# A change to a kernel

A Trainium2 kernel in raw Bass. Each change is traced through the code before it is run; then its result is given, and at the end why.

## The inputs

From the reference program:

~~~python
kernel_name = 'mk_gps_d2_gnn_r16_8a53b7'
~~~

The reference program's inputs, by name, type and shape:

~~~text
x: float32 [625, 768]
src: int32 [20000]
dst: int32 [20000]
L0_gnn_W1: float32 [768, 768]
L0_gnn_b1: float32 [768]
L0_gnn_W2: float32 [768, 768]
L0_gnn_b2: float32 [768]
L0_mix_w_map: float32 [2304, 768]
L0_mix_g_k: float32 [64]
L0_mix_b_k: float32 [64]
L0_mix_g_v: float32 [64]
L0_mix_b_v: float32 [64]
L0_mix_w_out: float32 [768, 768]
L0_mix_b_out: float32 [768]
L0_ffn_gate_w: float32 [8, 768]
L0_ffn_w1: float32 [8, 768, 192]
L0_ffn_b1: float32 [8, 192]
L0_ffn_w2: float32 [8, 192, 768]
L0_ffn_b2: float32 [8, 768]
L1_gnn_W1: float32 [1024, 768]
L1_gnn_att_src1: float32 [8, 128]
L1_gnn_att_dst1: float32 [8, 128]
L1_gnn_b1: float32 [1024]
L1_gnn_W2: float32 [768, 1024]
L1_gnn_att_src2: float32 [1, 768]
L1_gnn_att_dst2: float32 [1, 768]
L1_gnn_b2: float32 [768]
L1_mix_w_qkv: float32 [768, 2304]
L1_mix_w_proj: float32 [768, 768]
L1_mix_b_proj: float32 [768]
L1_ffn_Wr: float32 [8, 768]
L1_ffn_W1: float32 [8, 3072, 768]
L1_ffn_b1: float32 [8, 3072]
L1_ffn_W2: float32 [8, 768, 3072]
L1_ffn_b2: float32 [8, 768]
L1_ffn_sW1: float32 [3072, 768]
L1_ffn_sb1: float32 [3072]
L1_ffn_sW2: float32 [768, 3072]
L1_ffn_sb2: float32 [768]
~~~

## The kernel

This version passes the check below. Parts that the changes do not touch are left out, as marked.

~~~python
# ... lines 1 to 4 stand in the diff
F32R = mybir.dt.float32r
F16 = mybir.dt.float16
BF16 = mybir.dt.bfloat16
U16 = mybir.dt.uint16
I32 = mybir.dt.int32
U32 = mybir.dt.uint32
ACT = mybir.ActivationFunctionType
ALU = mybir.AluOpType
AX_X = mybir.AxisListType.X
P = 128
T = 625
TT = (T + P - 1) // P
TP = TT * P
LAST = T - (TT - 1) * P
SIZES = [P] * (TT - 1) + [LAST]
D = 768
KD = D // P
HALF = D // 2
# ... lines 23 to 38 left out
GW = 2 * P
# ... lines 40 to 53 left out
LN_EPS = 1e-5
SLOPE = 0.2
SPANS = [(0, 320), (320, 306)]
DEPTH = 4
HOT = 7
ALL = slice(None)
class Signal:
    def __init__(self, semaphore):
        self.semaphore, self.n, self.base = semaphore, 0, 0
    def one(self):
        self.n += 1
        return self.semaphore, 1
    def dma(self):
        self.n += 16
        return self.semaphore, 16
    def now(self):
        return self.semaphore, self.n
    def mark(self):
# ... lines 72 to 77 stand in the diff
    def next(self, evicted):
        i = self.k % len(self.banks)
        self.k += 1
        if self.until[i] is not None:
            self.pe.wait_ge(*self.until[i])
        self.until[i] = evicted
        return self.banks[i]
# ... lines 85 to 87 left out
def tok(t):
    return slice(t * P, (t + 1) * P)
def at(pair, *index):
    return pair[0].__getitem__(index), pair[1].__getitem__(index)
# ... lines 92 to 94 left out
def program(nc, ins, out, slots_dram, ctx):
    pe, act, dve, pool, sp = nc.tensor, nc.scalar, nc.vector, nc.gpsimd, nc.sync
    def sb(name, shape, dt=F32, scope=None):
        return (scope or ctx).enter_context(nc.sbuf_tensor(name, shape, dt))
    def pair(name, shape, scope=None):
        return sb(name + "_hi", shape, F32R, scope), sb(name + "_lo", shape, F32R, scope)
    signals = {}
    def sig(name):
        if name not in signals:
            signals[name] = Signal(ctx.enter_context(nc.semaphore(name)))
        return signals[name]
    def sigs(*names):
        found = [sig(n) for n in names]
        for s in found:
            s.mark()
        return found
    def stage_end(*ended):
        for engine in (act, dve, pool, sp):
            for s in ended:
                engine.wait_ge(*s.now())
    psum = [ctx.enter_context(nc.psum_tensor(f"bank{i}", [P, 512], F32)) for i in range(8)]
    ring = Ring(pe, psum)
    dve_own, act_own, pool_own = sig("vector_own"), sig("scalar_own"), sig("pool_own")
    def own_step(instruction):
        instruction.then_inc(*dve_own.one())
        dve.wait_ge(*dve_own.now())
# ... lines 121 to 184 left out
    weight_read = {}
# ... lines 186 to 222 left out
    def weights_hi(i):
        for n in split_after(i):
            weight_hi(n)
    def weights_lo(i):
        e0 = place["ffn1_w1", 0, 0]
        for n in split_after(i) if i < e0 else [i + 2] if i > e0 else []:
            weight_lo(n)
# ... lines 230 to 238 left out
    def product(dst, terms, first=True, last=True):
        terms = list(terms)
        for n, (a, b) in enumerate(terms):
            end = mm3(dst, a, b, first and n == 0, last and n == len(terms) - 1)
        return end
    def product_exact_a(dst, terms):
        terms = list(terms)
# ... lines 246 to 249 left out
    def upper(p, src):
        return act.activation(p[0], src, ACT.Copy)
    def lower(p, src):
        return dve.tensor_tensor(p[1], src, p[0].bitcast(F32), ALU.subtract)
    def spread_row(src, n):
        return src.rearrange("(a n) -> a n", a=1).broadcast_to([P, n])
    ident = sb("identity", [P, P])
# ... lines 257 to 260 left out
    xT = pair("xT", [P, KD, TP])
    with ExitStack() as scope:
        count_f32 = sb("edge_terms", [P, TT * TP // 2], F32, scope)
    count = sb("edge_count", [P, TT, TP], U16)
    bias0 = sb("bias_row", [P, D])
    expert_number = sb("expert_by_load", [P, E], I32)
    stats = sb("ln_stats", [P, TT, 2, 6])
    moments = sb("ln_moments", [P, TT, 2])
    rstd = sb("ln_rstd", [P, TT])
# ... lines 270 to 291 left out
        for a0, n in parts_of_16(LAST):
# ... lines 293 to 304 left out
    def layer_norm(xn, *x_ready, scalar_meanwhile=None, vector_meanwhile=None):
        var, std, normed, turned, xT_hi, xT_lo = sigs("ln_variance", "ln_deviation", "ln_normed", "xT_turned", "xT_hi", "xT_lo")
# ... lines 307 to 329 left out
        def scalar():
# ... lines 331 to 334 left out
            for t in range(TT):
                for c in range(2):
                    act.wait_ge(*turned.at(2 * t + c + 1))
                    upper(part(t, c), banks[2 * t + c][:, 0:3 * P].rearrange("p (k n) -> p k n", k=3)).then_inc(*xT_hi.one())
        def tensor():
            pe.wait_ge(constants.semaphore, 2)
            for t in range(TT):
                pe.wait_ge(*normed.at(t + 1))
                for c in range(2):
                    bank = ring.next(xT_lo.at(2 * t + c + 1))
                    banks.append(bank)
                    for k in range(3):
                        end = pe.transpose(bank[:, k * P:(k + 1) * P], xn[:, t, (3 * c + k) * P:(3 * c + k + 1) * P], ident[:, :])
                    end.then_inc(*turned.one())
        def part(t, c):
            return at(xT, ALL, slice(3 * c, 3 * c + 3), tok(t))
        banks = []
        tensor()
# ... lines 353 to 358 stand in the diff
            if n > 0:
                sp.wait_ge(*row_added.at(TT * n))
            sp.dma_start(bias0[:, :], spread_row(ins[name], D)).then_inc(*row_in.dma())
# ... lines 362 to 368 left out
    def counting_attention():
        c0 = place["mix0_kv", 0]
# ... lines 371 to 376 left out
        scope = ExitStack()
        kv = sb("mix0_kv", [P, 2, TT, HALF], F32, scope)
        KV = 3
        with ExitStack() as lent:
            xn = sb("xn0", [P, TT, D], F32, lent)
# ... lines 382 to 463 left out
        def tensor():
# ... lines 465 to 473 left out
            def per_head(grp):
                pk, pv = (2 * grp) % KV, (2 * grp + 1) % KV
                pe.wait_ge(*kv_lo.at(2 * grp + 2))
                for pr in range(3):
                    cols = slice(pr * P, (pr + 1) * P)
# ... lines 479 to 611 left out
        def vector():
# ... lines 613 to 683 left out
            def project(i, beside):
                dve.wait_ge(*(xT_ready if i == 0 else out_added.now()))
                for c in range(2):
                    cols = slice(c * HALF, (c + 1) * HALF)
# ... lines 688 to 727 left out
        xT_ready = layer_norm(xn, x_in.now(), scalar_meanwhile=first_weights_hi, vector_meanwhile=first_weights_lo)
        for until in ring.until[3:8]:
            pe.wait_ge(*until)
        ring.banks, ring.until, ring.k = psum[0:3], ring.until[0:3], 0
# ... lines 732 to 736 left out
        ring.banks, ring.until, ring.k = psum, ring.until + [packed.now()] * 5, 0
# ... lines 738 to 740 left out
    xT_ready = counting_attention()
    def graph_convolutions(xT_ready):
        c0 = place["gnn0_w1", 0]
        (looped, adj_hi, adj_lo, deg_full, deg_root, deg_inv, h_full, h_hi, h_lo, z_full, z_relu, z_hi, z_lo, y_full, y_added, b1_in) = sigs(
            "loops_added", "adj_hi", "adj_lo", "degree_full", "degree_root", "degree_inverse", "node_full", "node_hi", "node_lo",
            "hidden_full", "hidden_acted", "hidden_hi", "hidden_lo", "sum_full", "sum_added", "hidden_bias_landed")
        scope = ExitStack()
# ... lines 748 to 751 left out
        loops = sb("counts_with_loops", [P, TT, TP], F32, scope)
        deg_row = sb("deg_row", [P, TP], F32, scope)
        deg_col = sb("deg_col", [P, TT], F32, scope)
        h_banks, deg_banks, z_banks, y_banks = [], [], [], []
        rows = ("gnn0_b2", "mix0_b")
# ... lines 757 to 763 left out
        def tensor():
            def node(layer, n):
                c, t = divmod(n, TT)
                w = weight(f"gnn0_w{layer}", c)
                bank = ring.next(h_lo.at(2 * TT * (layer - 1) + n + 1))
                h_banks.append(bank)
                product(bank[:, 0:HALF], [(at(xT, ALL, k, tok(t)), at(w, ALL, k, ALL)) for k in range(KD)]).then_inc(*h_full.one())
            pe.wait_ge(*xT_ready)
            for n in range(4):
                node(1, n)
            pe.wait_ge(*adj_lo.at(1))
            pe.wait_ge(*ones_made.now())
            for i, (a0, n) in enumerate(((0, 320), (320, 320))):
                bank = ring.next(deg_root.at(i + 1))
                deg_banks.append(bank)
                product_exact_a(bank[:, 0:n], [(ones[:, :], at(adj, ALL, k, slice(a0, a0 + n))) for k in range(TT)]).then_inc(*deg_full.one())
            for t in range(TT):
                bank = ring.next(deg_root.at(2 + t + 1))
                deg_banks.append(bank)
                for k in range(TT):
                    pe.matmul(bank[:, 0:2], adj[0][:, k, tok(t)], ones[:, 0:2], start=(k == 0), stop=False)
                    end = pe.matmul(bank[:, 0:2], adj[1][:, k, tok(t)], ones[:, 0:2], start=False, stop=(k == TT - 1))
                end.then_inc(*deg_full.one())
            for n in range(4, 2 * TT):
                node(1, n)
            pe.wait_ge(*h_lo.at(2 * TT))
            pe.wait_ge(*adj_lo.at(1 + TT))
            for m in range(KD):
                for s, (a0, n) in enumerate(SPANS):
                    bank = ring.next(z_relu.at(2 * m + s + 1))
                    z_banks.append(bank)
                    product(bank[:, 0:n], [(at(h, ALL, k, slice(m * P, (m + 1) * P)), at(adj, ALL, k, slice(a0, a0 + n)))
                                           for k in range(TT)]).then_inc(*z_full.one())
            pe.wait_ge(*z_lo.at(2 * KD))
# ... lines 798 to 809 stand in the diff
                i = 2 * TT * (layer - 1) + n
                act.wait_ge(*h_full.at(i + 1))
                upper(at(h, ALL, t, slice(c * HALF, (c + 1) * HALF)), h_banks[i][:, 0:HALF]).then_inc(*h_hi.one())
                if t == TT - 1:
                    weight_read[c0 + 2 * (layer - 1) + c] = h_full.at(i + 1)
                    weights_hi(c0 + 2 * (layer - 1) + c)
            act.wait_ge(*looped.at(TT))
            upper(at(adj, ALL, ALL, ALL), loops[:, :, :]).then_inc(*adj_hi.one())
# ... lines 818 to 820 left out
            for i, (a0, n) in enumerate(((0, 320), (320, 320))):
                act.wait_ge(*deg_full.at(i + 1))
                act.activation(deg_row[:, a0:a0 + n], deg_banks[i][:, 0:n], ACT.Sqrt).then_inc(*deg_root.one())
            for t in range(TT):
                act.wait_ge(*deg_full.at(2 + t + 1))
                act.activation(deg_col[:, t:t + 1], deg_banks[2 + t][:, 0:1], ACT.Sqrt).then_inc(*deg_root.one())
            for t in range(TT):
                act.wait_ge(*looped.at(TT + t + 1))
                upper(at(adj, ALL, t, ALL), loops[:, t, :]).then_inc(*adj_hi.one())
# ... lines 830 to 832 left out
            for m in range(KD):
                for s, (a0, n) in enumerate(SPANS):
# ... lines 835 to 839 left out
                    act.activation(tmp, z_banks[i][:, 0:n], ACT.Relu, bias=bcol[:, m:m + 1]).then_inc(*z_relu.one())
                    act.wait_ge(*z_relu.now())
# ... lines 842 to 847 stand in the diff
                i = 2 * TT * (layer - 1) + n
                dve.wait_ge(*h_hi.at(i + 1))
                lower(at(h, ALL, t, slice(c * HALF, (c + 1) * HALF)), h_banks[i][:, 0:HALF]).then_inc(*h_lo.one())
                if t == TT - 1:
                    weights_lo(c0 + 2 * (layer - 1) + c)
            dve.tensor_copy(loops[:, :, :], count[:, :, :]).then_inc(*dve_own.one())
            dve.wait_ge(*dve_own.now())
            for t in range(TT):
                dve.tensor_tensor(loops[:, t, tok(t)], loops[:, t, tok(t)], ident[:, :], ALU.add).then_inc(*looped.one())
            dve.wait_ge(*adj_hi.at(1))
            lower(at(adj, ALL, ALL, ALL), loops[:, :, :]).then_inc(*adj_lo.one())
# ... lines 859 to 862 left out
            dve.reciprocal(deg_row[:, :], deg_row[:, :]).then_inc(*dve_own.one())
            dve.wait_ge(*deg_root.at(2 + TT))
            dve.reciprocal(deg_col[:, :], deg_col[:, :]).then_inc(*dve_own.one())
            dve.wait_ge(*dve_own.now())
            for t in range(TT):
                dve.scalar_tensor_tensor(loops[:, t, :], loops[:, t, :], deg_col[:, t:t + 1], deg_row[:, :],
                                         ALU.mult, ALU.mult).then_inc(*looped.one())
                dve.wait_ge(*adj_hi.at(1 + t + 1))
                lower(at(adj, ALL, t, ALL), loops[:, t, :]).then_inc(*adj_lo.one())
                node(1, 4 + t)
            node(1, 9)
            rows_add(rows)
            for i in range(2 * KD):
                m, (a0, n) = i // 2, SPANS[i % 2]
                dve.wait_ge(*z_hi.at(i + 1))
                lower(at(xT, ALL, m, slice(a0, a0 + n)), z_tmp[:, i % 2, 0:n]).then_inc(*z_lo.one())
# ... lines 879 to 898 stand in the diff
        iota8_i = sb("expert_number_int", [P, TT, E], I32, scope)
# ... lines 900 to 902 left out
        stage_end(numbered)
# ... lines 904 to 908 left out
    def router_memory(name, scope):
        gate = sb(name + "_gate", [P, KD, E], F32, scope)
        gp = pair(name + "_gate", [P, KD, E], scope)
        gT = pair(name + "_gatesT", [E, TP], scope)
# ... lines 913 to 936 left out
    def gates_tensor(gates, banks):
        pe.wait_ge(*gates_made.at(1))
        for t in range(TT):
            bank = ring.next(gT_lo_made.at(t + 1))
            banks.append(bank)
            pe.transpose(bank[0:E, 0:P], gates[:, 0, t, :], ident[:, :]).then_inc(*gates_turned.one())
    def gates_scalar(gT, banks):
        for t in range(TT):
            act.wait_ge(*gates_turned.at(t + 1))
            upper(at(gT, ALL, tok(t)), banks[t][0:E, 0:P]).then_inc(*gT_hi_made.one())
    def gates_vector(gT, banks):
# ... lines 948 to 954 stand in the diff
            "softmax_shifted", "softmax_exp", "selector_filled", "selector_made", "hidden_bias_landed", "expert_b2_landed", "expert_b2_hi", "expert_b2_lo",
            "hidden_full", "gate_rows_full", "hidden_acted", "hidden_gated", "hidden_hi", "hidden_lo", "sum_full", "sum_added",
            "count_float", "count_turned", "count_kept", "counts_unpacked", "edges_counted")
        scope = ExitStack()
        p = sb("ffn0_p", [P, TT, E], F32, scope)
        m = sb("ffn0_m", [P, 2, TT], F32, scope)
        gate, gp, gT, best, number, hot, work, rest, gates = router_memory("ffn0", scope)
# ... lines 962 to 965 left out
        b2p = pair("ffn0_b2", [E, D], scope)
        HK = KH0 // 2
        hT_hi = sb("ffn0_hT_hi", [P, HK, TP], F32R, scope)
        with ExitStack() as whole_scope:
            acted = sb("ffn0_acted", [P, HK, TP], F32, whole_scope)
        hT = (hT_hi, sb("ffn0_hT_lo", [P, HK, TP], F32R, scope))
        logit_rows = sb("ffn0_logits_of_experts", [E, TP], F32, scope)
        count_f = sb("count_float", [P, TT, TP], F32, scope)
# ... lines 974 to 979 stand in the diff
        def sync():
# ... lines 981 to 984 left out
        def gpsimd():
            for t in range(TT):
                pool.tensor_copy(count_f[:, t, :], count[:, t, :]).then_inc(*count_f_made.one())
# ... lines 988 to 994 left out
            for t in range(TT):
# ... lines 996 to 1007 stand in the diff
                    product(bank[0:E, 0:n], [(at(gp, ALL, k, ALL), at(xT, ALL, k, slice(a0, a0 + n))) for k in range(KD)]).then_inc(*logits_full.one())
            def logits_turned():
# ... lines 1010 to 1012 left out
                for t in range(TT):
                    end = pe.transpose(bank[:, t * E:(t + 1) * E], logit_rows[:, tok(t)], ident[0:E, 0:E])
                end.then_inc(*logits_full.one())
            def counts_turned():
                pe.wait_ge(*count_f_made.at(TT))
                for t in range(TT):
                    for k0, kn in PARTS:
                        bank = ring.next(count_kept.at(len(count_banks) + 1))
                        count_banks.append(bank)
                        for k in range(kn):
                            end = pe.transpose(bank[:, k * P:(k + 1) * P], count_f[:, k0 + k, tok(t)], ident[:, :])
                        end.then_inc(*count_turned.one())
# ... lines 1025 to 1031 stand in the diff
                product(bank[:, 0:n], [(at(w, ALL, k, slice(mm * P, (mm + 1) * P)), at(xT, ALL, k, span)) for k in range(KD)]).then_inc(*hid_full.one())
            def picked(i):
                hid, _, span, n = unit(i)
                bank = ring.next(gated.at(i + 1))
# ... lines 1036 to 1046 stand in the diff
            gates_tensor(gates, gate_banks)
            hidden(6)
# ... lines 1049 to 1052 left out
            for kh in range(2):
                for i in range(max(EARLY, 12 * kh), 12 * (kh + 1)):
                    hidden(i)
# ... lines 1056 to 1072 stand in the diff
                act.wait_ge(*hid_full.at(i + 1))
                if i >= 12:
                    act.wait_ge(*y_full.at(2 * TT))
                act.activation(acted[:, k, span], hid_banks[i][:, 0:n], ACT.Gelu, bias=b1[:, hid:hid + 1]).then_inc(*gelu.one())
            def hidden_upper(i):
                _, k, span, _ = unit(i)
                act.wait_ge(*gated.at(i + 1))
                upper(at(hT, ALL, k, span), acted[:, k, span]).then_inc(*h_hi.one())
            act.wait_ge(*gate_in.at(16))
            upper(at(gp, ALL, ALL, ALL), gate[:, :, :]).then_inc(*gate_hi.one())
# ... lines 1083 to 1097 stand in the diff
            act.wait_ge(*b2_in.at(16))
            upper(at(b2p, ALL, ALL), b2[:, :]).then_inc(*b2_hi.one())
            hidden(5)
            act.wait_ge(*count_f_made.at(TT))
            for i in range(2 * TT):
                t, (k0, kn) = i // 2, PARTS[i % 2]
                act.wait_ge(*count_turned.at(i + 1))
                act.activation(count[:, t, k0 * P:(k0 + kn) * P], count_banks[i][:, 0:kn * P], ACT.Copy).then_inc(*count_kept.one())
# ... lines 1106 to 1111 left out
            for kh in range(2):
                for i in range(max(EARLY, 12 * kh), 12 * (kh + 1)):
                    hidden(i)
                    hidden_upper(i)
                    if i % 6 == 5:
# ... lines 1117 to 1125 stand in the diff
                dve.wait_ge(*gelu.at(i + 1))
                dve.wait_ge(*pick_full.at(i + 1))
                dve.tensor_tensor(acted[:, k, span], acted[:, k, span], pick_banks[i][:, 0:n], ALU.mult).then_inc(*gated.one())
                dve.wait_ge(*gated.now())
                dve.wait_ge(*h_hi.at(i + 1))
                lower(at(hT, ALL, k, span), acted[:, k, span]).then_inc(*h_lo.one())
            dve.wait_ge(*gate_hi.at(1))
            lower(at(gp, ALL, ALL, ALL), gate[:, :, :]).then_inc(*gate_lo.one())
            dve.wait_ge(*logits_kept.at(3))
            own_step(dve.tensor_reduce(m[:, 0, :], p[:, :, :], AX_X, ALU.max))
            dve.tensor_tensor(p[:, :, :], p[:, :, :], over_e(m[:, 0, :]), ALU.subtract).then_inc(*soft_low.one())
# ... lines 1137 to 1148 left out
            lower(at(b2p, ALL, ALL), b2[:, :]).then_inc(*b2_lo.one())
            gates_vector(gT, gate_banks)
            weights_lo(c0)
            dve.wait_ge(*x_ready)
            for kh in range(2):
                for i in range(12 * kh, 12 * (kh + 1)):
# ... lines 1155 to 1191 stand in the diff
            "attended_full", "attended", "attended_turned", "attended_hi", "attended_lo", "sum_full", "sum_added",
            "pads_blank", "pads_hi")
        scope = ExitStack()
        DO = DH + 1
# ... lines 1196 to 1201 left out
        WORK = 3
# ... lines 1203 to 1207 left out
        ROWS = [P] * (TT - 1) + [LAST + 1]
# ... lines 1209 to 1212 left out
        def sync():
            sp.wait_ge(*x_ready)
            sp.dma_start(bias0[:, :], spread_row(ins["mix1_b"], D)).then_inc(*row_in.dma())
            sp.dma_start(outs[:, 0, :], spread_row(ins["gat_b2"], D)).then_inc(*row_in.dma())
            weights_load(c0 + 8 + DEPTH - 1)
# ... lines 1218 to 1225 stand in the diff
            def keys(grp):
                keys_or_values(2 * grp, lambda t: elu_made.at(KEYS[grp] + t + 1))
# ... lines 1228 to 1292 left out
        def scalar():
            def elu(j, bank, wide, dst, dst_free=None):
                part = work[:, j % WORK, 0:wide]
# ... lines 1296 to 1321 left out
            def per_head(grp):
                for n in range(3 * grp, 3 * grp + 3):
                    act.wait_ge(*heads_full.at(n + 1))
                    for h in range(2):
                        blk = slice(h * DH, (h + 1) * DH)
                        cols = slice(h * DO, (h + 1) * DO)
                        upper(at(att, blk, n, cols), head_banks[n][blk, cols]).then_inc(*att_hi.one())
            def turned(t):
# ... lines 1330 to 1333 left out
                for g in range(2):
                    act.wait_ge(*o_turned.at(2 * t + g + 1))
                    upper(at(outT, ALL, t % 2, slice(3 * g, 3 * g + 3), slice(0, n)),
# ... lines 1337 to 1339 left out
                act.activation(half[:, :, :], blank, ACT.Copy).then_inc(*pads_hi.one())
            act.activation(vp[0][:, :, :, DH], ones_f[:, 0:TT * HG].rearrange("p (t h) -> p t h", t=TT), ACT.Copy).then_inc(*pads_hi.one())
# ... lines 1342 to 1347 stand in the diff
            weight_read[c0 + 1] = kv_full.at(2 * TT)
            weights_hi(c0 + 1)
            queries(0)
            per_head(0)
            weight_read[c0 + 2] = q_full.at(6)
            weights_hi(c0 + 2)
# ... lines 1354 to 1370 left out
        def vector():
            def elu(j, bank, wide, dst):
                part = work[:, j % WORK, 0:wide]
# ... lines 1374 to 1391 left out
            def per_head(grp):
                for n in range(3 * grp, 3 * grp + 3):
                    for h in range(2):
                        blk = slice(h * DH, (h + 1) * DH)
                        cols = slice(h * DO, (h + 1) * DO)
# ... lines 1397 to 1405 left out
            def attend(t):
                n = ROWS[t]
                for g in range(2):
# ... lines 1409 to 1413 left out
                    dve.tensor_tensor(outs[0:n, t % 2, g * HALF:(g + 1) * HALF].rearrange("p (h d) -> p h d", d=DH), by_head[:, :, 0:DH],
                                      inverse[0:n, g, :].unsqueeze(2).broadcast_to([n, HG, DH]), ALU.mult).then_inc(*o_ready.one())
                    dve.wait_ge(*o_ready.now())
            def turned(t):
# ... lines 1418 to 1422 left out
            def project(t, c):
                n = ROWS[t]
                cols = slice(c * HALF, (c + 1) * HALF)
                dve.wait_ge(*row_added.at(1 + TT))
                dve.wait_ge(*out_full.at(2 * t + c + 1))
                dve.tensor_tensor(x[0:n, t, cols], x[0:n, t, cols], out_banks[2 * t + c][0:n, 0:HALF], ALU.add).then_inc(*out_added.one())
# ... lines 1429 to 1434 stand in the diff
            weights_lo(c0 + 1)
            queries(0)
            per_head(0)
            weights_lo(c0 + 2)
            keys(1)
            weights_lo(c0 + 3)
# ... lines 1441 to 1448 left out
            for t in range(TT):
# ... lines 1450 to 1452 left out
                if t + 1 < TT:
                    turned(t + 1)
                if t == 2:
# ... lines 1456 to 1461 stand in the diff
        stage_end(out_added, out_full, o_full, o_lo, o_hi, row_added)
        scope.close()
# ... lines 1464 to 1470 stand in the diff
                 "att_rows_landed", "node_full", "node_hi", "node_lo", "scored", "score_turned", "score_hi", "score_lo", "rows_full", "rows_kept",
                 "edge_acted", "edge_made", "edge_exp", "edge_scaled", "ex_turned", "ex_hi", "ex_lo", "hidden_full", "hidden_acted", "hidden_hi", "hidden_lo",
                 "gat_y_full", "gat_y_added", "scored2", "h2_hi", "h2_lo", "sum_full", "sum_added")
        (x_kept, x_back, b1_in, pick_filled, pick_made, log_made, terms_made, edges_known,
         att_in, h_full, h_hi, h_lo, scored, score_turned, score_hi, score_lo, rows_full, rows_kept,
         e_acted, e_made, e_exp, e_scaled, ex_turned, ex_hi, ex_lo, z_full, z_relu, z_hi, z_lo,
         y_full, y_added, scored2, h2_hi, h2_lo, o_full, o_added) = sigs(*names)
# ... lines 1478 to 1503 left out
        free = KD * GW
# ... lines 1505 to 1508 left out
        h_banks, turn_banks, row_banks, ex_banks, z_banks, y_banks, o_banks = [], [], [], [], [], [], []
# ... lines 1510 to 1543 left out
        def sync():
            sp.dma_start(b1[:, :], ins["gat_b1"]).then_inc(*b1_in.dma())
            for grp in range(4):
                cols = slice(grp * GW, (grp + 1) * GW)
# ... lines 1548 to 1565 left out
        def gpsimd():
# ... lines 1567 to 1575 left out
            def terms(u, grp, h, t):
# ... lines 1577 to 1921 left out
        sync()
# ... lines 1923 to 1929 stand in the diff
        (xn_stored, b1_in, b1s_in, pad_made, pad_hi, pad_lo, sh_full, sh_relu, sh_hi, sh_lo, shy_full, x_added, best_apart, best_exp,
         before_filled, before_made, number_made, chosen_sum, chosen_cut, chosen_made, rank_full, rank_kept, b2_in, b2_hi, b2_lo,
         gate_b2_full, total_full, total_kept, rows_by_rank, ordered, b1_ordered, overflow_known, gates_by_load, gates_stored, slot_hot, slot_hot_used, tokens_known, gathered0, gathered1,
         r_full, r_part, r_sum, r_hi, r_lo, chunk_done, y_part, y_sum, y_turned, y_kept, rows_added0, rows_added1, row_gates_kept, out_stored) = sigs(
# ... lines 1934 to 1963 left out
        slot_bank, y_banks, yT_banks = psum[7], psum[4:8], psum[2:8]
        HALVES = [(0, TP // 2), (TP // 2, TP // 2)]
        Y_OUT = {(0, 0): (0, 1), (0, 1): (2, 3), (0, 2): (4,), (1, 0): (5,)}
        xT_ready = layer_norm(token_rows, x_ready)
        xn_ready, xn_turned = sig("ln_normed").now(), sig("xT_turned").now()
        turned, xe_hi, xe_lo = sigs("xT_turned", "xT_hi", "xT_lo")
        slot_bank_free = ring.until[7]
        ring.banks, ring.until, ring.k = psum[0:7], ring.until[0:7], 0
        scope = ExitStack()
        gate, gp, gT, best, e_number, hot, work, rest, gates = router_memory("ffn1", scope)
        logits = sb("ffn1_logits", [P, TT, E], F32, scope)
        b2p = pair("ffn1_b2", [E, D], scope)
# ... lines 1976 to 1978 left out
        before = sb("before", [P, P], F32R, scope)
# ... lines 1980 to 2112 left out
        def turn_tensor(e, j):
            r = e % 2
            n, c = divmod(j, 2)
            rows = tiles_of[e][n][1]
            pe.wait_ge(*gathered[r].at(16 * sum(len(tiles_of[i]) for i in range(r, e + 1, 2))))
            bank = ring.next(xe_lo.at(len(turn_banks) + 1))
            turn_banks.append(bank)
            for k in range(3):
                end = pe.transpose(bank[:, k * P:k * P + rows], xg[0:rows, r, n, (3 * c + k) * P:(3 * c + k + 1) * P], ident[0:rows, 0:rows])
            end.then_inc(*turned.one())
# ... lines 2123 to 2150 left out
        def routed_tensor():
            def hidden(bank, w, m, x_e, width):
                both, first = bank[:, 0:2 * width].rearrange("p (a n) -> p a n", a=2), bank[:, 0:width]
                hi, lo = at(w, ALL, ALL, slice(m * P, (m + 1) * P))
                for k in range(KD):
                    if k < KD - 1:
                        pe.matmul(both, hi[:, k, :], x_e[:, k, :, 0:width], start=(k == 0), stop=False)
                        pe.matmul(first, lo[:, k, :], x_e[:, k, 0, 0:width], start=False, stop=False)
                    else:
                        pe.matmul(first, lo[:, k, :], x_e[:, k, 0, 0:width], start=False, stop=False)
                        end = pe.matmul(both, hi[:, k, :], x_e[:, k, :, 0:width], start=False, stop=True)
                return end
# ... lines 2163 to 2173 left out
            def y_turn_tensor(e, j):
                n, half = divmod(j, 2)
                a0, rows = tiles_of[e][n]
# ... lines 2177 to 2253 left out
        def turn_scalar(e, j):
            r = e % 2
            n, c = divmod(j, 2)
            a0, rows = tiles_of[e][n]
# ... lines 2258 to 2268 left out
        def shared_scalar():
# ... lines 2270 to 2277 left out
            for c in range(NCH + 1):
                if c < NCH:
                    for m in range(3):
                        for s, (a0, n) in enumerate(SPANS):
                            i = 6 * c + 2 * m + s
                            part = hst[:, i % 2, 0:n]
# ... lines 2284 to 2304 left out
        def routed_scalar():
# ... lines 2306 to 2330 left out
            def y_turn_scalar(e, j):
                n, half = divmod(j, 2)
                rows = tiles_of[e][n][1]
# ... lines 2334 to 2376 left out
        def route_vector(step):
# ... lines 2378 to 2408 left out
            if GATE_B2 <= step < GATE_B2 + TT:
                t = step - GATE_B2
                dve.wait_ge(*x_added.now())
                for c in range(2):
                    cols = slice(c * HALF, (c + 1) * HALF)
# ... lines 2414 to 2463 left out
        def turn_vector(e, j):
            r = e % 2
            n, c = divmod(j, 2)
            a0, rows = tiles_of[e][n]
# ... lines 2468 to 2504 left out
        def routed_vector():
            def hidden_sum(e, i):
                width = CAPS[e]
                part = ht[:, i % 3, 0:width]
# ... lines 2509 to 2547 left out
        ring.banks, ring.until, ring.k = psum[0:4], ring.until[0:4], 0
# ... lines 2549 to 2593 left out
            def tensor():
                pe.wait_ge(*s_gather.at(16))
                for c in range(2):
                    for k in range(3):
                        end = pe.transpose(psum[c][:, k * P:(k + 1) * P], xg[:, 0, 0, (3 * c + k) * P:(3 * c + k + 1) * P], ident[:, :])
                    end.then_inc(*s_pe.one())
                for c in range(NCH):
                    w1 = [w_[:, 0, :].rearrange("p (k n) -> p k n", k=KD) for w_ in (whi, wlo)]
                    w2 = [w_[:, 1, :].rearrange("p (k n) -> p k n", k=3) for w_ in (whi, wlo)]
                    pe.wait_ge(*s_dve.at(4 + 5 * c + 2))
                    for m in range(3):
                        product(psum[m][:, 0:P], [(at(w1, ALL, k, slice(m * P, (m + 1) * P)), at(xT, ALL, k, slice(0, P)))
                                                  for k in range(KD)]).then_inc(*s_pe.one())
                    pe.wait_ge(*s_dve.at(4 + 5 * (c + 1)))
                    for half in range(2):
                        end = product(y_banks[half][:, 0:HALF], [(at(h_spilt, ALL, k, slice(0, P)), at(w2, ALL, k, slice(half * HALF, (half + 1) * HALF)))
                                                                 for k in range(3)], first=(c == 0), last=(c == NCH - 1))
                    end.then_inc(*s_pe.one())
# ... lines 2612 to 2722 left out
~~~

## The check

Each version is built for the chip and then run in the instruction-level simulator with its race detector on. The run must end, and the outputs must be finite and agree with the reference within bounds. A version can fail by a data race, a semaphore race, a deadlock, NaN or inf, wrong values, a read of memory that it has not written, or a refusal by the build. The simulator fills memory that was never written with NaN and refuses most reads of bytes that still belong to an earlier tile.

## Change 1, to the kernel above

~~~diff
--- before.py
+++ after.py
@@ -1,4 +1,5 @@
 from contextlib import ExitStack
+from typing import Callable, NamedTuple
 import concourse.bass as bass
 from concourse import mybir
 F32 = mybir.dt.float32
@@ -72,6 +73,15 @@
         self.base = self.n
     def at(self, n):
         return self.semaphore, self.base + n
+class TileNorm(NamedTuple):
+    stats_vector: Callable
+    root_scalar: Callable
+    scale_vector: Callable
+    turn_tensor: Callable
+    upper_scalar: Callable
+    lower_vector: Callable
+    last_tile: Callable
+    ready: list
 class Ring:
     def __init__(self, pe, banks):
         self.pe, self.banks, self.until, self.k = pe, banks, [None] * len(banks), 0
@@ -353,6 +363,57 @@
         scalar()
         vector()
         return xT_lo.now()
+    def tile_norm(memory, *xT_free, pending=0):
+        var, std, normed, turned, xT_hi, xT_lo = (sig(n) for n in ("ln_variance", "ln_deviation", "ln_normed", "xT_turned", "xT_hi", "xT_lo"))
+        before = {s: s.now()[1] + (pending if s in (turned, xT_hi, xT_lo) else 0) for s in (var, std, normed, turned, xT_hi, xT_lo)}
+        def nth(s, n):
+            return s.semaphore, before[s] + n
+        places = memory.rearrange("p a n -> p (a n)")[:, 0:4 * D].rearrange("p (r d) -> p r d", r=4)
+        banks = []
+        def part(t, c):
+            return at(xT, ALL, slice(3 * c, 3 * c + 3), tok(t))
+        def stats_vector(t):
+            for h in range(2):
+                dve.bn_stats(stats[:, t, h, :], x[:, t, h * HALF:(h + 1) * HALF]).then_inc(*dve_own.one())
+            dve.wait_ge(*dve_own.now())
+            own_step(dve.bn_aggr(moments[:, t, :], stats[:, t, :, :].rearrange("p a b -> p (a b)")))
+            dve.tensor_scalar(rstd[:, t:t + 1], moments[:, t, 1:2], LN_EPS, None, ALU.add).then_inc(*var.one())
+        def root_scalar(t):
+            act.wait_ge(*nth(var, t + 1))
+            act.activation(rstd[:, t:t + 1], rstd[:, t:t + 1], ACT.Sqrt).then_inc(*std.one())
+        def scale_vector(t):
+            dve.wait_ge(*nth(std, t + 1))
+            own_step(dve.reciprocal(rstd[:, t:t + 1], rstd[:, t:t + 1]))
+            if t >= 4:
+                dve.wait_ge(*nth(turned, 2 * (t - 4) + 2))
+            dve.tensor_scalar(places[:, t % 4, :], x[:, t, :], moments[:, t, 0:1], rstd[:, t:t + 1], ALU.subtract, ALU.mult).then_inc(*normed.one())
+        def turn_tensor(t):
+            pe.wait_ge(*nth(normed, t + 1))
+            for c in range(2):
+                bank = ring.next(nth(xT_lo, 2 * t + c + 1))
+                banks.append(bank)
+                for k in range(3):
+                    end = pe.transpose(bank[:, k * P:(k + 1) * P], places[:, t % 4, (3 * c + k) * P:(3 * c + k + 1) * P], ident[:, :])
+                end.then_inc(*turned.one())
+        def upper_scalar(t):
+            if t == 0:
+                for free in xT_free:
+                    act.wait_ge(*free)
+            for c in range(2):
+                act.wait_ge(*nth(turned, 2 * t + c + 1))
+                upper(part(t, c), banks[2 * t + c][:, 0:3 * P].rearrange("p (k n) -> p k n", k=3)).then_inc(*xT_hi.one())
+        def lower_vector(t):
+            for c in range(2):
+                dve.wait_ge(*nth(xT_hi, 2 * t + c + 1))
+                lower(part(t, c), banks[2 * t + c][:, 0:3 * P].rearrange("p (k n) -> p k n", k=3)).then_inc(*xT_lo.one())
+        def last_tile():
+            upper_scalar(TT - 1)
+            lower_vector(TT - 1)
+            for engine in (act, dve, pool, sp):
+                engine.wait_ge(*nth(turned, 2 * TT))
+                engine.wait_ge(*nth(xT_lo, 2 * TT))
+        return TileNorm(stats_vector, root_scalar, scale_vector, turn_tensor, upper_scalar, lower_vector, last_tile,
+                        [nth(xT_lo, 2 * t + 2) for t in range(TT)])
     row_in, row_added = sig("row_landed"), sig("row_added")
     def rows_load(names):
         for n, name in enumerate(names):
@@ -798,12 +859,14 @@
             for n in range(2 * TT):
                 node(2, n)
             pe.wait_ge(*h_lo.at(4 * TT))
-            for c in range(2):
-                for t in range(TT):
-                    bank = ring.next(y_added.at(TT * c + t + 1))
+            for t in range(TT):
+                for c in range(2):
+                    bank = ring.next(y_added.at(2 * t + c + 1))
                     y_banks.append(bank)
                     product(bank[:, 0:HALF], [(at(adj, ALL, k, tok(t)), at(h, ALL, k, slice(c * HALF, (c + 1) * HALF)))
                                               for k in range(TT)]).then_inc(*y_full.one())
+                if t > 0:
+                    norm.turn_tensor(t - 1)
         def scalar():
             def node(layer, n):
                 c, t = divmod(n, TT)
@@ -842,6 +905,10 @@
                     upper(at(xT, ALL, m, slice(a0, a0 + n)), tmp).then_inc(*z_hi.one())
             for n in range(2 * TT):
                 node(2, n)
+            for t in range(TT):
+                norm.root_scalar(t)
+                if t > 0:
+                    norm.upper_scalar(t - 1)
         def vector():
             def node(layer, n):
                 c, t = divmod(n, TT)
@@ -879,20 +946,26 @@
             for n in range(2 * TT):
                 node(2, n)
             dve.wait_ge(*row_added.now())
-            for c in range(2):
-                cols = slice(c * HALF, (c + 1) * HALF)
-                for t in range(TT):
-                    i = TT * c + t
+            for t in range(TT):
+                for c in range(2):
+                    cols = slice(c * HALF, (c + 1) * HALF)
+                    i = 2 * t + c
                     dve.wait_ge(*y_full.at(i + 1))
                     dve.tensor_tensor(x[:, t, cols], x[:, t, cols], y_banks[i][:, 0:HALF], ALU.add).then_inc(*y_added.one())
+                dve.wait_ge(*y_added.now())
+                norm.stats_vector(t)
+                norm.scale_vector(t)
+                if t > 0:
+                    norm.lower_vector(t - 1)
+        norm = tile_norm(loops[:, :, :])
         tensor()
         scalar()
         vector()
         sync()
         stage_end(y_added, y_full, h_hi)
         scope.close()
-        return y_added.now()
-    x_ready = graph_convolutions(xT_ready)
+        return y_added.now(), norm
+    x_ready, norm = graph_convolutions(xT_ready)
     iota8 = sb("expert_number", [P, TT, E])
     numbered = sig("experts_numbered")
     with ExitStack() as scope:
@@ -948,7 +1021,8 @@
         for t in range(TT):
             dve.wait_ge(*gT_hi_made.at(t + 1))
             lower(at(gT, ALL, tok(t)), banks[t][0:E, 0:P]).then_inc(*gT_lo_made.one())
-    def dense_experts(xT_ready, x_ready):
+    def dense_experts(norm, x_ready):
+        xT_ready = norm.ready
         c0 = place["ffn0_w1", 0]
         (soft_low, soft_exp, sel_filled, sel_made, b1_in, b2_in, b2_hi, b2_lo, hid_full, pick_full, gelu, gated, h_hi, h_lo, y_full, y_added,
          count_f_made, count_turned, count_kept, blanks_made, count_marked) = sigs(
@@ -974,6 +1048,7 @@
         LOGIT_SPANS = ((0, 320), (320, 320))
         ROWS = [P] * (TT - 1) + [LAST + 1]
         EARLY = 7
+        SUMS = [[(t, c) for c in range(2) for t in range(TT)], [(t, c) for t in range(TT) for c in range(2)]]
         logit_banks, gate_banks, hid_banks, pick_banks, y_banks, count_banks = [], [], [], [], [], []
         blanks = count_f[:, 0:TT // 2 + 1, :].rearrange("p t n -> p (t n)").bitcast(U16)[:, 0:TT * TP].rearrange("p (t n) -> p t n", t=TT)
         PARTS = ((0, 3), (3, 2))
@@ -996,12 +1071,13 @@
                 pool.wait_ge(*count_kept.at(2 * TT))
                 pool.tensor_scalar(blanks[:, t, :], count[:, t, :], 0.0, float(NO_EDGE), ALU.is_equal, ALU.mult).then_inc(*blanks_made.one())
         def unit(i):
-            hid = i // 2
-            a0, n = SPANS[i % 2]
+            hid = i // 6 * 3 + i % 3
+            a0, n = SPANS[i % 6 // 3]
             return hid, hid % HK, slice(a0, a0 + n), n
         def tensor():
             def logits():
                 pe.wait_ge(*gate_lo.at(1))
+                pe.wait_ge(*xT_ready[-1])
                 for s, (a0, n) in enumerate(LOGIT_SPANS):
                     bank = ring.next(logits_kept.at(s + 1))
                     logit_banks.append(bank)
@@ -1025,7 +1101,7 @@
             def hidden(i):
                 hid, _, span, n = unit(i)
                 w = weight("ffn0_w1", i // 6)
-                pe.wait_ge(*xT_ready)
+                pe.wait_ge(*xT_ready[-1 if i % 6 // 3 else (SPANS[0][1] - 1) // P])
                 bank = ring.next(gelu.at(i + 1))
                 hid_banks.append(bank)
                 mm = hid % 3
@@ -1036,11 +1112,12 @@
                 pick_banks.append(bank)
                 product_exact_a(bank[:, 0:n], [(sel[:, hid, :], at(gT, ALL, span))]).then_inc(*pick_full.one())
             hidden(0)
+            norm.turn_tensor(TT - 1)
             hidden(1)
+            hidden(2)
             logits()
-            hidden(2)
+            hidden(3)
             logits_turned()
-            hidden(3)
             hidden(4)
             hidden(5)
             counts_turned()
@@ -1056,17 +1133,19 @@
                     picked(i)
                 pe.wait_ge(*h_lo.at(12 * (kh + 1)))
                 pe.wait_ge(*b2_lo.at(1))
-                for c in range(2):
+                for i, (t, c) in enumerate(SUMS[kh]):
                     w = weight("ffn0_w2", 2 * kh + c)
                     cols = slice(c * HALF, (c + 1) * HALF)
-                    for t, n in enumerate(ROWS):
-                        rows = slice(t * P, t * P + n)
-                        bank = ring.next(y_added.at(2 * TT * kh + TT * c + t + 1))
-                        y_banks.append(bank)
-                        terms = [(at(hT, ALL, k, rows), at(w, ALL, k, ALL)) for k in range(HK)]
-                        if kh == 0:
-                            terms.append((at(gT, ALL, rows), at(b2p, ALL, cols)))
-                        product(bank[0:n, 0:HALF], terms).then_inc(*y_full.one())
+                    n = ROWS[t]
+                    rows = slice(t * P, t * P + n)
+                    bank = ring.next(y_added.at(2 * TT * kh + i + 1))
+                    y_banks.append(bank)
+                    terms = [(at(hT, ALL, k, rows), at(w, ALL, k, ALL)) for k in range(HK)]
+                    if kh == 0:
+                        terms.append((at(gT, ALL, rows), at(b2p, ALL, cols)))
+                    product(bank[0:n, 0:HALF], terms).then_inc(*y_full.one())
+                    if kh == 1 and c == 1 and t > 0:
+                        norm2.turn_tensor(t - 1)
         def scalar():
             def hidden(i):
                 hid, k, span, n = unit(i)
@@ -1083,15 +1162,15 @@
             act.wait_ge(*b1_in.at(16))
             hidden(0)
             hidden(1)
+            hidden(2)
             for s, (a0, n) in enumerate(LOGIT_SPANS):
                 act.wait_ge(*logits_full.at(s + 1))
                 act.activation(logit_rows[:, a0:a0 + n], logit_banks[s][0:E, 0:n], ACT.Copy).then_inc(*logits_kept.one())
-            hidden(2)
+            hidden(3)
             act.wait_ge(*logits_full.at(3))
             act.activation(p[:, :, :], logit_banks[2][:, 0:TT * E].rearrange("p (t e) -> p t e", e=E), ACT.Copy).then_inc(*logits_kept.one())
             act.wait_ge(*soft_low.at(1))
             act.activation(p[:, :, :], p[:, :, :], ACT.Exp).then_inc(*soft_exp.one())
-            hidden(3)
             act.wait_ge(*sel_filled.at(3))
             act.activation(sel[:, :, :], sel_f[:, :, :], ACT.Copy).then_inc(*sel_made.one())
             hidden(4)
@@ -1117,9 +1196,16 @@
                         c = i % 12 // 6
                         weight_read[c0 + 4 * kh + c] = hid_full.at(i + 1)
                         weights_hi(c0 + 4 * kh + c)
-                for c in range(2):
-                    weight_read[c0 + 4 * kh + 2 + c] = y_full.at(2 * TT * kh + TT * (c + 1))
-                    weights_hi(c0 + 4 * kh + 2 + c)
+                if kh == 0:
+                    for c in range(2):
+                        weight_read[c0 + 2 + c] = y_full.at(TT * (c + 1))
+                        weights_hi(c0 + 2 + c)
+            weight_read[c0 + 6] = weight_read[c0 + 7] = y_full.at(4 * TT)
+            weights_hi(c0 + 6)
+            for t in range(TT):
+                norm2.root_scalar(t)
+                if t > 0:
+                    norm2.upper_scalar(t - 1)
         def vector():
             def hidden(i):
                 _, k, span, n = unit(i)
@@ -1155,37 +1241,41 @@
                     hidden(i)
                     if i % 6 == 5 and i > 5:
                         weights_lo(c0 + 4 * kh + i % 12 // 6)
-                for c in range(2):
+                if kh == 0:
+                    dve.wait_ge(*blanks_made.at(TT))
+                    dve.tensor_tensor(count[:, :, :], count[:, :, :], blanks, ALU.add).then_inc(*count_marked.one())
+                else:
+                    dve.wait_ge(*y_added.at(2 * TT))
+                    dve.wait_ge(*count_marked.at(1))
+                    weights_lo(c0 + 6)
+                for j, (t, c) in enumerate(SUMS[kh]):
                     cols = slice(c * HALF, (c + 1) * HALF)
-                    if kh == 1:
-                        dve.wait_ge(*y_added.at(2 * TT))
-                    elif c == 0:
-                        dve.wait_ge(*blanks_made.at(TT))
-                        dve.tensor_tensor(count[:, :, :], count[:, :, :], blanks, ALU.add).then_inc(*count_marked.one())
-                    for t, n in enumerate(ROWS):
-                        i = 2 * TT * kh + TT * c + t
-                        dve.wait_ge(*y_full.at(i + 1))
-                        dve.tensor_tensor(x[0:n, t, cols], x[0:n, t, cols], y_banks[i][0:n, 0:HALF], ALU.add).then_inc(*y_added.one())
-                    weights_lo(c0 + 4 * kh + 2 + c)
+                    i = 2 * TT * kh + j
+                    n = ROWS[t]
+                    dve.wait_ge(*y_full.at(i + 1))
+                    dve.tensor_tensor(x[0:n, t, cols], x[0:n, t, cols], y_banks[i][0:n, 0:HALF], ALU.add).then_inc(*y_added.one())
+                    if kh == 0 and t == TT - 1:
+                        weights_lo(c0 + 2 + c)
+                    if kh == 1 and c == 1:
+                        dve.wait_ge(*y_added.now())
+                        norm2.stats_vector(t)
+                        norm2.scale_vector(t)
+                        if t > 0:
+                            norm2.lower_vector(t - 1)
+        norm2 = tile_norm(count_f[:, :, :], hid_full.at(24), pending=2)
+        tensor()
+        norm.last_tile()
         gpsimd()
-        tensor()
         scalar()
         vector()
         sync()
         stage_end(y_added, y_full, h_hi, h_lo, count_marked)
         scope.close()
-        return y_added.now()
-    with ExitStack() as scope:
-        xn = sb("xn1", [P, TT, D], F32, scope)
-        xT_ready = layer_norm(xn, x_ready)
-        stage_end(sig("xT_turned"), sig("xT_hi"), sig("xT_lo"))
-    x_ready = dense_experts(xT_ready, x_ready)
-    with ExitStack() as scope:
-        xn = sb("xn2", [P, TT, D], F32, scope)
-        xT_ready = layer_norm(xn, x_ready)
-        stage_end(sig("xT_turned"), sig("xT_hi"), sig("xT_lo"))
-    def normalised_attention(xT_ready, x_ready):
+        return y_added.now(), norm2
+    x_ready, norm = dense_experts(norm, x_ready)
+    def normalised_attention(norm, x_ready):
         c0 = place["mix1_kv", 0]
+        xT_ready = norm.ready
         (kv_full, kv_hi, kv_lo, heads_full, att_hi, att_lo, q_full, elu_low, elu_exp, elu_made, elu_hi, elu_lo,
          o_full, o_ready, o_turned, o_hi, o_lo, out_full, out_added, pads_blank, pads_hi) = sigs(
             "kv_full", "kv_hi", "kv_lo", "heads_full", "att_hi", "att_lo", "q_full", "q_low", "q_exp", "q_ready", "q_hi", "q_lo",
@@ -1218,8 +1308,10 @@
         def tensor():
             def keys_or_values(n, evicted):
                 w = weight("mix1_kv", n)
-                pe.wait_ge(*xT_ready)
                 for t in range(TT):
+                    if n == 0 and t == 2:
+                        norm.turn_tensor(TT - 1)
+                    pe.wait_ge(*xT_ready[t])
                     bank = ring.next(evicted(t))
                     kv_banks.append(bank)
                     product(bank[:, 0:HALF], [(at(xT, ALL, k, tok(t)), at(w, ALL, k, ALL)) for k in range(KD)]).then_inc(*kv_full.one())
@@ -1342,6 +1434,7 @@
             act.activation(vp[1][:, :, :, DH], work[:, 0, 0:TT * HG].rearrange("p (t h) -> p t h", t=TT), ACT.Copy).then_inc(*pads_hi.one())
             act.wait_ge(*pads_hi.now())
             keys(0)
+            weights_hi(c0 - 1)
             weight_read[c0] = kv_full.at(TT)
             weights_hi(c0)
             values(0)
@@ -1429,6 +1522,7 @@
             dve.memset(work[:, :, :], 0.0).then_inc(*pads_blank.one())
             dve.wait_ge(*pads_hi.at(4))
             keys(0)
+            weights_lo(c0 - 1)
             weights_lo(c0)
             biases()
             values(0)
@@ -1456,6 +1550,7 @@
                     weights_lo(c0 + 6)
                 project(t, 1)
         tensor()
+        norm.last_tile()
         scalar()
         vector()
         sync()
@@ -1464,7 +1559,7 @@
         return out_added.now()
     row_in.mark()
     row_added.mark()
-    x_ready = normalised_attention(xT_ready, x_ready)
+    x_ready = normalised_attention(norm, x_ready)
     def graph_attention(xT_ready, x_ready):
         c0 = place["gat_w1", 0]
         names = ("tokens_stored", "x_back", "hidden_bias_landed", "selector_filled", "selector_made", "counts_read", "edge_terms_made", "edges_counted",
@@ -1923,7 +2018,7 @@
         stage_end(o_added, o_full, ex_hi, h2_hi, x_kept)
         gat.close()
         return o_added.now()
-    x_ready = graph_attention(xT_ready, x_ready)
+    x_ready = graph_attention(norm.ready[-1], x_ready)
     def sparse_experts(x_ready):
         c0 = place["ffn1_w1", "shared", 0]
         e0 = place["ffn1_w1", 0, 0]
~~~

### Trace

1. The hunks, in order.
 - Imports and a `TileNorm` tuple.
 - `tile_norm`: per-tile layer norm over `x`, `stats`, `moments`, `rstd`, `xT`, four row places in borrowed memory, and six `ln_`/`xT_` semaphores.
 - Graph convolution: `y` order becomes t outer, c inner. Norm steps are woven into PE, ACT and DVE, with the places in `loops`. It returns `norm`.
 - Dense experts: `SUMS`, a new `unit`, finer xT waits, `hidden(2)` and `hidden(3)` moved, `norm.turn_tensor(4)` after `hidden(0)`, and `norm2` in `count_f`. `weights_hi/lo(c0 + 6)` move and those of `c0 + 7` leave. `gpsimd()` comes after `tensor()` and `last_tile()`.
 - The two separate norms with `xn1` and `xn2` go.
 - Attention: waits per tile, turn of tile 4 at t == 2, `weights_*(c0 - 1)` after `keys(0)`, and `last_tile`.
 - `graph_attention` receives `norm.ready[-1]`.

2. Size of the places. `[:, 0:4 * D]` is 3072 floats. `loops` and `count_f` each hold 5 * 640 = 3200, so four rows fit. Tile 4 uses place 0, and `dve.wait_ge(*nth(turned, 2 * (t - 4) + 2))` waits for turned 2, the two transposes of tile 0. The reuse is ordered.

3. Semaphore bases. The first `norm` takes each `now()`, with all earlier uses already emitted. When `norm2` is made, `norm` has emitted five var, std and normed but only 8 each of turned, xT_hi and xT_lo. The missing 2 each come from `norm.turn_tensor(TT - 1)` and `last_tile`. `pending=2` is added to exactly those three, so bases become +10. The later `layer_norm` marks after attention has emitted the rest. Each of these semaphores has one incrementing engine, so no wait can be met by mixed sources.

4. Arithmetic within a tile. `dve.wait_ge(*y_added.now())` precedes `bn_stats` on x. Stats are waited before `bn_aggr`; `own_step` waits for the aggregate. The add increments var, ACT waits it, roots, increments std; DVE waits std, and the reciprocal is waited. The Trainium skill says that a DVE read-after-write needs such a wait; each one here has it. SBUF operands start at partition 0, and transposes go to PSUM as fp32.

5. Does writing places into `loops` hit a reader? ACT's `upper(at(adj, ALL, t, ALL), loops[:, t, :])` is covered by DVE's `adj_hi.at(1 + t + 1)`. DVE's own reads came long before, and adj_lo passes through PE into z. No reader remains.

6. Does `upper_scalar(0)` overwrite z in xT while PE still reads it? With no `xT_free`, ACT waits turned 1. That transpose follows every `node(2, n)` on PE, and matmuls complete in program order by the skill. It also follows the `h_lo.at(4 * TT)` wait. Closed. For `norm2`, `hid_full.at(24)` covers the last w1 reads.

7. PE against ACT and DVE in the graph stage.
 - PE: y00 y01 y10 y11 T0 T0 y20 y21 T1 T1 and so on.
 - ACT: root 0, root 1, upper 0.
 - DVE: sums of tile 0, stats 0, scale 0; sums of tile 1, scale 1, lower 0.
 - Trip t = 1: T0 needs normed 1, which needs root 0 only. Upper 0 needs T0, and lower 0 needs upper 0.
 - T2's first bank was T0's, needing xT_lo 1, made in DVE's trip 1.
 - Last: T3 follows y41, then upper 3 and lower 3 end the loops. There is no cycle.

8. Tile 4 is turned after `scope.close()`. Are place 0's bytes overwritten first? `iota8` and its integer copy are allocated meanwhile, 160 B each, and pool may write them. The scope opens with lines 748 to 751, left out, before `loops`; a stack layout would put 320 B below `loops`, though the placement is not shown. In the dense stage `last_tile` makes act, dve, pool and sp wait turned 10 before their stage code, and `gpsimd()` now follows it. So `count_f` writes cannot overtake the transpose. Attention has the same guard.

9. Dense ring: the eight banks before H0 are y30 y31 T2 T2 y40 y41 T3 T3. H0 takes y30's; T4 takes y31's and T2's; H1 T2's; H2 y40's; L0 y41's; L1 and H3 T3's; L2 H0's. The xT_lo values needed are at most 8, done in the graph stage, and gelu 1 comes from ACT's `hidden(0)`. T4 reaches ACT and DVE in `last_tile`, first in their dense code. H4 and H5 take T4's banks and need xT_lo 9 and 10. ACT order H0 H1 H2, logits 1 and 2, H3, logits 3 matches PE.

10. `unit`: i = 0..5 gives hid 0,1,2,0,1,2 with spans 0,0,0,1,1,1; i = 23 gives hid 11, span 1. Each weight still covers six units. Span 0 ends at 320, so `(320 - 1) // P` = 2 covers columns to 384. ACT's write of tile 4 touches columns 512 to 639, which H0 does not read. Each (hid, span) occurs once, so acted, hi and lo stay element-aligned.

11. `count_f` as places. Pool writes it, PE transposes it, pool puts `blanks` over it after `count_kept.at(2 * TT)`, and DVE reads them in the add that raises count_marked. DVE in kh 1 waits `count_marked.at(1)` before any scale. Closed.

12. Weight splits in kh 1. ACT issues `weights_hi(c0 + 6)` before `root_scalar(0)`, and DVE issues `weights_lo(c0 + 6)` before the sums. If that split waited for `weight_read[c0 + 6]`, which is y_full 20, PE would stop at T0 needing root 0, a cycle. `weight_hi` and `split_after` are left out. New `keys(0)` needs weight c0 split by index c0 - 2, so the look-ahead is at least two. With three slots, c0 + 8 replaces c0 + 5, which is bound by hid_full 24, and nothing cycles; with two it would.

13. The companion move speaks to that: only index c0 - 1, whose target would replace c0 + 6, is postponed past the sums, while c0 + 6 is advanced on DVE. That fits three slots. It is evidence but not the deciding line, so the hang remains a possibility.

14. Kh 1 otherwise: PE, ACT and DVE weave as in step 7. `SUMS[1]` index i gives y_full and y_added 2 * TT + i + 1 on both sides. `SUMS[0]` is the old order, and DVE releases c0 + 2 + c after t = 4 of each c.

15. Attention: keys t = 0, 1 wait xT_lo 2 and 4, then tile 4 turns, and t = 4 waits xT_lo 10. ACT and DVE reach `last_tile` after stage_end without needing a key. `values(0)` needs c0 + 1, split before `keys(0)` on both engines, while PE reaches values after keys. No cycle. Any other wait in the omitted PE lines is not shown.

16. Weighing. The riskiest access is PE's read of tile 4's place in freed memory, closed by `engine.wait_ge(*nth(turned, 2 * TT))`. The one open point is the slot count behind `weights_hi(c0 + 6)`; the printed pattern favours no wait on y_full. The forecast is a pass, with deadlock the main alternative.

Verdict before the run: it passes the check (chance of passing: 74 in 100).

### Result

The version passed the check.

## Why change 1 passed

A near version deadlocked:

~~~text
DeadlockException: Deadlock detected!
simulate(): machine quiescent with 9 timeline(s) still parked — deadlock:
  Core 0: DVE waits for ACT, ACT waits for PE, PE waits for DVE.
  The program has branches, so an instruction said to be still to come may never run.
  Core 0: DVE is stuck at I-5721 (TensorTensor, kernel.py:263): xT_hi (Sem149) is 18 and must be >= 27. ACT I-5717 (Activation, kernel.py:261) would add 1, but ACT is stuck at it; 49 more instructions would add to it.
[cut]
~~~

From that version to this one (the hunks that bear on the fault; one other is left out):

~~~diff
--- before.py
+++ after.py
@@ -364,6 +364,9 @@
         vector()
         return xT_lo.now()
-    def tile_norm(memory, *xT_free):
-        var, std, normed, turned, xT_hi, xT_lo = sigs("ln_variance", "ln_deviation", "ln_normed", "xT_turned", "xT_hi", "xT_lo")
+    def tile_norm(memory, *xT_free, pending=0):
+        var, std, normed, turned, xT_hi, xT_lo = (sig(n) for n in ("ln_variance", "ln_deviation", "ln_normed", "xT_turned", "xT_hi", "xT_lo"))
+        before = {s: s.now()[1] + (pending if s in (turned, xT_hi, xT_lo) else 0) for s in (var, std, normed, turned, xT_hi, xT_lo)}
+        def nth(s, n):
+            return s.semaphore, before[s] + n
         places = memory.rearrange("p a n -> p (a n)")[:, 0:4 * D].rearrange("p (r d) -> p r d", r=4)
         banks = []
@@ -398,16 +401,18 @@
                     act.wait_ge(*free)
             for c in range(2):
-                act.wait_ge(*turned.at(2 * t + c + 1))
+                act.wait_ge(*nth(turned, 2 * t + c + 1))
                 upper(part(t, c), banks[2 * t + c][:, 0:3 * P].rearrange("p (k n) -> p k n", k=3)).then_inc(*xT_hi.one())
         def lower_vector(t):
             for c in range(2):
-                dve.wait_ge(*xT_hi.at(2 * t + c + 1))
+                dve.wait_ge(*nth(xT_hi, 2 * t + c + 1))
                 lower(part(t, c), banks[2 * t + c][:, 0:3 * P].rearrange("p (k n) -> p k n", k=3)).then_inc(*xT_lo.one())
         def last_tile():
             upper_scalar(TT - 1)
             lower_vector(TT - 1)
-            stage_end(turned, xT_hi, xT_lo)
+            for engine in (act, dve, pool, sp):
+                engine.wait_ge(*nth(turned, 2 * TT))
+                engine.wait_ge(*nth(xT_lo, 2 * TT))
         return TileNorm(stats_vector, root_scalar, scale_vector, turn_tensor, upper_scalar, lower_vector, last_tile,
-                        [xT_lo.at(2 * t + 2) for t in range(TT)])
+                        [nth(xT_lo, 2 * t + 2) for t in range(TT)])
     row_in, row_added = sig("row_landed"), sig("row_added")
     def rows_load(names):
@@ -1258,5 +1263,5 @@
                         if t > 0:
                             norm2.lower_vector(t - 1)
-        norm2 = tile_norm(count_f[:, :, :], hid_full.at(24))
+        norm2 = tile_norm(count_f[:, :, :], hid_full.at(24), pending=2)
         tensor()
         norm.last_tile()
~~~

The easiest place to break is the overlap of two norms on the same six semaphores. `norm2 = tile_norm(...)` is built before `norm.last_tile()` is emitted, so norm's last tile is still owed when norm2 takes its base. The rule comes from the code: `mark` sets `self.base = self.n`, and `at` adds the base current when it is called.

The near version used `sigs(...)`, which marks, and called `xT_hi.at(...)` late. Before that point `xT_hi` has 10 increments from the first layer norm and 8 from norm's tiles 0 to 3, so the base became 18. `lower_vector(4)` then asked for 18 + 9 = 27, where its first half is increment 19. The message prints exactly this: `xT_hi` is 18 "and must be >= 27". ACT likely parked on `turned` in the same way, and PE then on something DVE owed.

This version freezes the bases: `before = {s: s.now()[1] + ...}` is taken once per norm, and `nth` reads it. Norm keeps base 10, so its last tile waits for 19 and 20. `pending=2` gives norm2 base 20 on `turned`, `xT_hi` and `xT_lo`. The explicit waits in `last_tile` also replace `stage_end`, whose `now()`, taken after `tensor()`, would count norm2's eight turns: 28 where norm's own end is 20.

On a chip. No chip run of this version is shown, and a pass in the simulator leaves that open.

The trace in hindsight. The forecast was right. Step 3 decided it: 8 increments emitted, 2 owed, base +10. It did not say that late calls of `at` would move with a mark, which is what the near run shows.

Step 2 is false in "turned 2, the two transposes of tile 0": tile 0 has six transposes, three per half, and two increments; the wait itself is right.

Steps 12 and 13 rested on the left-out weight splitting; the pass settles that `weights_hi(c0 + 6)` makes no cycle in the simulator. Step 8 took 160 B, which assumes eight experts, and a stack layout, which is not printed. The pass shows only that the simulator found no overlap there.

To carry over. When a stage's last tile is emitted after the next user of the same semaphores has been built, check that each wait's base is frozen per user and counts the increments still owed.
